# A change to a kernel

A Trainium2 kernel in raw Bass. Each change is traced through the code before it is run; then its result is given, and at the end why.

## The inputs

The reference program's inputs, by name, type and shape:

~~~text
x: float32 [32, 128, 512]
fside_16xSxS_0: float32 [16, 128, 128]
cond_64: float32 [32, 64]
mask_BxS_bk0: bool [32, 128]
mask_BxS_bf1: bool [32, 128]
L0_cond_g_in: float32 [512]
L0_cond_null_attn_bias: float32 [16]
L0_cond_Wq: float32 [512, 1024]
L0_cond_Wkv: float32 [512, 128]
L0_cond_Wo: float32 [1024, 512]
L0_cond_g_out: float32 [512]
L1_cond_g_norm: float32 [512]
L1_cond_Wq: float32 [512, 1024]
L1_cond_Wkv: float32 [512, 128]
L1_cond_q_scale: float32 [64]
L1_cond_k_scale: float32 [64]
L1_cond_null_attn_bias: float32 [16]
L1_cond_w0: float32 [1, 512]
L1_cond_b0: float32 [512]
L1_cond_g0: float32 [512]
L1_cond_w1: float32 [512, 512]
L1_cond_b1: float32 [512]
L1_cond_g1: float32 [512]
L1_cond_w2: float32 [512, 16]
L1_cond_b2: float32 [16]
L1_cond_Wout: float32 [1024, 512]
L1_cond_g_out: float32 [512]
~~~

## The kernel

This version passes the check below. Parts that the changes do not touch are left out, as marked.

~~~python
from contextlib import ExitStack
import concourse.bass as bass
from concourse import mybir
ALU = mybir.AluOpType
ACT = mybir.ActivationFunctionType
AX = mybir.AxisListType
F32 = mybir.dt.float32
F32R = mybir.dt.float32r
I32 = mybir.dt.int32
U8 = mybir.dt.uint8
P = 128
B = 32
D = 512
H = 16
DH = 64
INNER = H * DH
LAYERS = 2
N = LAYERS * B
KC = D // P
OC = INNER // P
QKV = INNER + 2 * DH
HALF = P // 2
LOW = P + 2
UP = HALF + 2
LOWS = 2 * LOW
GW = 2 * LOW + 2 * UP
PW = 2 * P + 2 * HALF
G = 4
HG = H // G
PARTS = [(0, 6), (6, 6), (12, 4)]
# ... lines 31 to 37 stand in the diff
    return t[:, LOWS:GW].rearrange("p (e j) -> p e j", e=2)
def block_columns(k):
    return (k * LOW, (k + 1) * LOW) if k < 2 else (LOWS + (k - 2) * UP, LOWS + (k - 1) * UP)
def part_columns(p):
    first, count = PARTS[p]
    return first * DH, QKV if p == len(PARTS) - 1 else (first + count) * DH
def count(m, d=0):
    layer, b = m
    return b + (layer * B + 1 + d)
def wait(e, sem, m, d=0, by=1):
# ... lines 48 to 50 left out
def wait_in_layer1(e, sem, m, d=0):
# ... lines 52 to 54 left out
def step_count(at):
    return count(at(3)) if at(3) is not None else count(at(-1), 4)
def is_item(m, layer, b):
    return isinstance(m[1], int) and m == (layer, b)
def opens_layer(m):
    return is_item(m, m[0], 0)
def item_of(n):
    return lambda d: ((n + d) // B, (n + d) % B) if 0 <= n + d < N else None
def stream(e, step, between=None):
    def straight(first, last):
        for n in range(first, last):
            if between:
                between(n)
            step(item_of(n))
    straight(0, FIRST)
    for layer in range(LAYERS):
        with e.Fori(FIRST, LAST + 1) as i:
            step(lambda d: (layer, i + d))
        straight(layer * B + LAST + 1, (layer + 1) * B + FIRST if layer + 1 < LAYERS else N + 2)
def build(nc, x, bias0, cond, mask0, mask1, g_in, null_bias, wq, wkv, wo, g_out, q_scale, k_scale,
          w0, b0, g0, w1, b1, g1, w2, b2, out):
    x_mid = nc.dram_tensor("x_mid", (B, P, D), F32, kind="Internal").ap()
    table = nc.dram_tensor("bias_table", (H, P, 2 * P), F32, kind="Internal").ap()
    x_of = [x, x_mid]
    out_of = [x_mid, out]
    with ExitStack() as ctx:
# ... lines 81 to 84 left out
        def sem(name):
            return ctx.enter_context(nc.semaphore(name))
        def sems(name, n):
            return [sem(f"{name}{i}") for i in range(n)]
        wq_h = sb("wq_h", [P, KC, QKV], F32R)
        wq_l = sb("wq_l", [P, KC, QKV], F32R)
        wo_h = sb("wo_h", [P, OC, D], F32R)
        wo_l = sb("wo_l", [P, OC, D], F32R)
        wq_raw = sb("wq_raw", [P, KC, QKV])
        wo_raw = sb("wo_raw", [P, OC, D])
        bias = sb("bias", [P, LAYERS, G, GW])
        causal = sb("causal", [P, P])
        causal_low = sb("causal_low", [P, P])
        causal_up = sb("causal_up", [P, HALF])
        mask = sb("mask", [P, LAYERS, B, P], U8)
        g_in_sb = sb("g_in_sb", [P, LAYERS, KC])
        g_out_sb = sb("g_out_sb", [P, LAYERS, D])
        null_bias_sb = sb("null_bias_sb", [P, LAYERS, H])
        null_k = sb("null_k", [P, DH])
        null_k_col = sb("null_k_col", [P, 1])
        qs_col = sb("qs_col", [P, 1])
        ks_col = sb("ks_col", [P, 1])
        null_kn = sb("null_kn", [P, LAYERS])
        null_v = sb("null_v", [P, DH])
# ... lines 109 to 114 left out
        minus_half = sb("minus_half", [P, 8])
        x_in = sb("x_in", [P, D])
        x_res = sb("x_res", [P, D])
        xn = sb("xn", [P, D])
        xt_h = sb("xt_h", [P, KC, P], F32R)
        xt_l = sb("xt_l", [P, KC, P], F32R)
# ... lines 121 to 128 left out
        ss = sb("ss", [P, H + 1])
        ssc = sb("ssc", [P, H + 1])
        rnorm = sb("rnorm", [P, H + 1])
# ... lines 132 to 140 left out
        neg_m = sb("neg_m", [P, H])
        esum = sb("esum", [P, H])
        rden = sb("rden", [P, H])
# ... lines 144 to 149 left out
        y_out = sb("y_out", [P, 2, D])
        y_t, x_out = y_out[:, 0, :], y_out[:, 1, :]
        w1_sb = sb("w1_sb", [P, KC, D])
        w2_sb = sb("w2_sb", [P, KC, H])
        b2_col = sb("b2_col", [H, 1])
        pos_i = sb("pos_i", [P, 1], I32)
        pos = sb("pos", [P, 1])
        table_sb = squares[0:H, 0:2 * P]
        g1_b = sb("g1_b", [P, D])
        row_of = lambda t: t[:, :, :].rearrange("p a j -> p (a j)")[:, 0:D]
        w0_b, b0_b, b1_b = row_of(p_raw), row_of(s_sb), wq_raw[:, 0, 0:D]
        g_b = [row_of(p_sb), g1_b[:, :]]
        net_moments = sb("net_moments", [P, 6])
        net_mean_var = sb("net_mean_var", [P, 2])
        net_var_eps = sb("net_var_eps", [P, 1])
        net_rstd = sb("net_rstd", [P, 1])
        net = y_out[:, 0, :]
        net_t = y_out[:, 1, :].rearrange("p (c t) -> p c t", c=KC)
        net_e = wq_raw[:, 1, 0:D]
        bank_s = [psum("bank_s0"), psum("bank_s1")]
        bank_p = psum("bank_p")
        bank_q = [psum("bank_q0"), psum("bank_q1")]
        bank_o = psum("bank_o")
        bank_t = psum("bank_t")
# ... lines 174 to 180 stand in the diff
        mask_loaded = sems("mask_loaded", LAYERS)
# ... lines 182 to 187 stand in the diff
        table_stored = sem("table_stored")
        bias1_loaded = sem("bias1_loaded")
        consts_ready = sem("consts_ready")
        causal_ready = sem("causal_ready")
        nk_step = sem("nk_step")
        nulls_placed = sem("nulls_placed")
        wq_h_ready = sems("wq_h_ready", 3)
        wq_ready = sems("wq_ready", 3)
        wo_h_ready = sem("wo_h_ready")
        wo_ready = sems("wo_ready", 2)
# ... lines 198 to 210 left out
        q_psum = sems("q_psum", 3)
        q_copied = sem("q_copied")
        squares_ready = sems("squares_ready", 3)
        q_sum = sems("q_sum", 3)
        q_clamp = sems("q_clamp", 3)
        q_norm = sems("q_norm", 3)
        q_done = sems("q_done", 3)
        qt_psum = sems("qt_psum", 2)
        qt_h_ready = sems("qt_h_ready", 2)
        qt_ready = sems("qt_ready", 2)
# ... lines 221 to 226 left out
        bias_ready = sems("bias_ready", G)
        s_psum = sems("s_psum", G)
        s_ready = sems("s_ready", G)
        neg_m_ready = sems("neg_m_ready", G)
        exp_ready = sems("exp_ready", G)
        rden_ready = sems("rden_ready", G)
        p_ready = sems("p_ready", G)
        pt_psum = sems("pt_psum", G)
        pt_h_ready = sems("pt_h_ready", G)
        pt_ready = sems("pt_ready", G)
        pv_psum = sems("pv_psum", 2)
        ot_h_ready = sems("ot_h_ready", 2)
        ot_ready = sems("ot_ready", 2)
        wo_half = sems("wo_half", 2)
# ... lines 241 to 247 left out
        (POS, PRE1, ST1, MV1, VE1, RSTD1, CEN1, GAIN1, EXP1, PLUS1, REC1, SILU1, TP1, TCOPY1,
         MM1, PRE2, ST2, MV2, VE2, RSTD2, CEN2, GAIN2, EXP2, PLUS2, REC2, SILU2, TP2, TCOPY2,
# ... lines 250 to 252 left out
        def _(e):
            def load_wq(layer):
                for p, (first, n) in enumerate(PARTS):
                    cols = slice(first * DH, (first + n) * DH)
                    e.dma_start(wq_raw[:, :, cols], wq[layer][:, cols].rearrange("(c p) n -> p c n", p=P))\
                        .then_inc(wq_loaded[p], 16)
                e.dma_start(wq_raw[:, :, INNER:QKV], wkv[layer].rearrange("(c p) n -> p c n", p=P))\
                    .then_inc(wq_loaded[2], 16)
            def load_wo(layer):
# ... lines 262 to 269 stand in the diff
                e.dma_start(dst, src).then_inc(net_loaded, 16)
            def load_x(m):
                e.dma_start(x_in[:, :], x_of[m[0]][m[1]]).then_inc(x_loaded, 16)
            def low_and_up(layer, pair):
                rows = slice(pair * HALF, (pair + 1) * HALF)
                groups = bias[rows, layer, :, :]
# ... lines 276 to 288 stand in the diff
            def load_bias1():
                line, head = 2 * P - 1, 2 * P * P
                for pair in range(2):
                    low, up = low_and_up(1, pair)
                    for dst, first, keys in ((low, HALF, P), (up, 0, HALF)):
                        for k in range(2):
                            shifted = bass.AP(table.tensor, (2 * pair + k) * head + first * line + P - 1,
                                              [[line, HALF], [HG * head, G], [1, keys]])
                            e.dma_start(dst[:, :, k, :], shifted).then_inc(bias1_loaded, 16)
            def step(at):
                if (m := at(-1)) is not None:
                    wait(e, x_out_ready, m, -1)
                    e.dma_start(x_res[:, :], x_of[m[0]][m[1]]).then_inc(res_loaded, 16)
                if (m := at(3)) is not None:
                    wait(e, xn_ready, m, -1)
# ... lines 304 to 334 stand in the diff
            net_load(w1_sb[:, :, :], w1.rearrange("(c p) n -> p c n", p=P))
            net_load(b1_b, row(b1).broadcast_to([P, D]))
            net_load(g_b[1], row(g1).broadcast_to([P, D]))
            net_load(w2_sb[:, :, :], w2.rearrange("(c p) n -> p c n", p=P))
            net_load(b2_col[:, :], b2.rearrange("(h a) -> h a", a=1))
            wait(e, xn_ready, (0, 1))
            load_x((0, 2))
# ... lines 342 to 348 stand in the diff
            e.memset(ident[:, :], 0.0).then_inc(consts_ready, 1)
            e.memset(minus_half[:, :], -0.5).then_inc(consts_ready, 1)
            e.iota(pos_i[:, :], pattern=[[0, 1]], base=P - 1, channel_multiplier=-1).then_inc(consts_ready, 1)
            e.wait_ge(consts_ready, 3)
            e.affine_select(out=ident[:, :], in_=ident[:, :], compare_op=ALU.not_equal, fill=1.0, base=0,
                            pattern=[[-1, P]], channel_multiplier=1).then_inc(consts_ready, 1)
            def row(v):
                return v.rearrange("(a n) -> a n", a=1)
# ... lines 357 to 362 stand in the diff
                    small(qs_col[rows, :], q_scale.rearrange("(d a) -> d a", a=1))
                    small(ks_col[rows, :], k_scale.rearrange("(d a) -> d a", a=1))
# ... lines 365 to 370 stand in the diff
            def net_deviation(ve):
                e.wait_ge(net_step, ve)
                e.tensor_tensor(net_rstd[:, :], net_var_eps[:, :], minus_half[:, 0:1], ALU.pow).then_inc(net_step, 1)
            def blocks_of(layer, rows):
                groups = bias[rows, layer, :, :]
                return [groups[:, :, 0:LOWS].rearrange("p g (e j) -> p g e j", e=2),
                        groups[:, :, LOWS:GW].rearrange("p g (e j) -> p g e j", e=2)]
            def causal_masks():
# ... lines 379 to 384 left out
                e.affine_select(out=causal_low[:, :], in_=causal_low[:, :], compare_op=ALU.is_ge, fill=-BIG,
                                base=HALF, pattern=[[-1, P]], channel_multiplier=1)
                e.affine_select(out=causal_up[:, :], in_=causal_up[:, :], compare_op=ALU.is_ge, fill=-BIG,
                                base=-HALF, pattern=[[-1, HALF]], channel_multiplier=1).then_inc(causal_ready, 1)
                e.wait_ge(causal_ready, 2)
                e.tensor_copy(causal_low[HALF:P, :], causal[HALF:P, :]).then_inc(causal_ready, 1)
                e.wait_ge(causal_ready, 3)
                e.tensor_copy(causal_up[0:HALF, :], causal[0:HALF, 0:HALF]).then_inc(causal_ready, 1)
                e.wait_ge(causal_ready, 4)
            def never_seen():
                e.memset(mask_row[:, 0:2], 0.0)
                for layer in range(LAYERS):
                    for blocks in blocks_of(layer, slice(0, P)):
                        last = e.memset(blocks[:, :, :, 1], -BIG)
                last.then_inc(nulls_placed, 1)
            def place_nulls(layer):
                placed = 4 * layer
                for pair in range(2):
                    rows = slice(pair * HALF, (pair + 1) * HALF)
                    of_pair = null_bias_sb[rows, layer, :].rearrange("p (g r e) -> p r g e", g=G, r=2)
                    for blocks in blocks_of(layer, rows):
                        placed += 1
                        e.wait_ge(nulls_placed, placed)
                        e.tensor_copy(blocks[:, :, :, 0], of_pair[:, pair, :, :]).then_inc(nulls_placed, 1)
                e.wait_ge(nulls_placed, placed + 1)
            def mask_bias0():
                e.wait_ge(bias0_loaded, 16 * BIAS_LOADS)
                e.wait_ge(causal_ready, 4)
                low, up = blocks_of(0, slice(0, P))
                for blocks, seen, keys in ((low, causal_low, P), (up, causal_up, HALF)):
                    keyed = blocks[:, :, :, 2:2 + keys]
                    for g in range(G):
                        last = e.tensor_tensor(keyed[:, g, :, :], keyed[:, g, :, :],
                                               seen[:, :].unsqueeze(1).broadcast_to([P, 2, keys]), ALU.add)
                last.then_inc(causal_ready, 1)
            def output_weights(layer, half):
                for c in range(4 * half, 4 * half + 4):
# ... lines 422 to 433 stand in the diff
                        e.wait_ge(causal_ready, 5)
                    else:
                        e.wait_ge(bias1_loaded, 16 * BIAS_LOADS)
                if g == 1:
                    wait(e, mask_ready, m)
                wait(e, s_ready[(g + 2) % G], m, -1 if g < 2 else 0)
                to, of = bias_g[:, g % 2, :], bias[:, m[0], g, :]
                e.tensor_tensor(low_blocks(to), low_blocks(of),
                                mask_row[:, :].unsqueeze(1).broadcast_to([P, 2, LOW]), ALU.add)
                e.tensor_tensor(up_blocks(to), up_blocks(of),
                                mask_row[:, 0:UP].unsqueeze(1).broadcast_to([P, 2, UP]), ALU.add)\
                    .then_inc(bias_ready[g], 1)
            def normalise(m, g):
# ... lines 447 to 449 left out
                e.tensor_tensor(to[:, 0:2 * P].rearrange("p (e j) -> p e j", e=2), low_blocks(of)[:, :, 2:LOW],
                                r[:, 0:2, :].broadcast_to([P, 2, P]), ALU.mult)
                e.tensor_tensor(to[:, 2 * P:PW].rearrange("p (e j) -> p e j", e=2), up_blocks(of)[:, :, 2:UP],
                                r[:, 2:4, :].broadcast_to([P, 2, HALF]), ALU.mult).then_inc(p_ready[g], 1)
            def norms(m, p):
# ... lines 455 to 463 left out
                e.tensor_tensor(rnorm[:, first:first + n], ssc[:, first:first + n], minus_half[:, 0:n], ALU.pow)\
                    .then_inc(q_norm[p], 1)
            def inverse_deviations(at):
                if at(3) is None and at(-1) is None:
                    return
                e.wait_ge(var_eps_done, step_count(at))
                e.tensor_tensor(rstd[:, :], var_eps[:, :], minus_half[:, 0:2], ALU.pow).then_inc(rstd_done, 1)
            def step(at):
                def on(d, stage, *which):
                    if at(d) is not None:
                        stage(at(d), *which)
                on(0, masked_bias, 3)
                on(0, normalise, 0)
                on(1, norms, 0)
                on(1, norms, 1)
# ... lines 479 to 511 stand in the diff
            def net_copy(tp, copy):
                e.wait_ge(net_step, tp)
                e.activation(net_t, bank_t[:, :].rearrange("p (c t) -> p c t", c=KC), ACT.Copy).then_inc(net_step, 1)
            def project_weights(layer, p):
# ... lines 516 to 522 stand in the diff
                    e.activation(wq_h[:, c, lo:hi], wq_raw[:, c, lo:hi], ACT.Copy, scale=g_in_sb[:, layer, c:c + 1])\
                        .then_inc(wq_h_ready[p], 1)
            def output_weights(layer, half):
                e.wait_ge(wo_loaded, 16 * (layer + 1))
                if layer:
                    e.wait_ge(wo_half[half], B)
                for c in range(4 * half, 4 * half + 4):
                    e.activation(wo_h[:, c, :], wo_raw[:, c, :], ACT.Copy).then_inc(wo_h_ready, 1)
            def split_xt(m):
                wait(e, xt_psum, m)
                wait(e, q_psum[2], m, -1)
                e.activation(xt_h[:, :, :], bank_t[:, :].rearrange("p (c t) -> p c t", c=KC), ACT.Copy)\
# ... lines 535 to 547 left out
            def split_qt(m, half):
                wait(e, qt_psum[half], m)
                wait(e, s_psum[2 * half + 1], m, -1)
                e.activation(qt_h[:, 2 * half:2 * half + 2, :, :],
                             bank_t[:, :].rearrange("p (g u t) -> p g u t", g=2, u=2),
                             ACT.Copy).then_inc(qt_h_ready[half], 1)
            def split_kt(m):
                wait(e, kt_psum, m)
                wait(e, s_psum[3], m, -1)
                for half in range(2):
                    r = slice(half * DH, (half + 1) * DH)
                    last = e.activation(kt_h[r, half, 2:LOW], bank_t[r, 0:P], ACT.Copy)
                last.then_inc(kt_h_ready, 1)
            def split_v(m):
# ... lines 562 to 565 left out
                for half in range(2):
                    r = slice(half * DH, (half + 1) * DH)
                    last = e.activation(v_h[r, 2, r], v_raw[0:HALF, :], ACT.Copy)
                last.then_inc(v_h_ready, 1)
            def exps(m, g):
                wait(e, neg_m_ready[g], m)
                wait(e, p_ready[(g + 2) % G], m, -1 if g < 2 else 0)
                for k in range(HG):
                    h = HG * g + k
                    lo, hi = block_columns(k)
                    last = e.activation(p_raw[:, g % 2, lo:hi], s_sb[:, g % 2, lo:hi], ACT.Exp,
                                        bias=neg_m[:, h:h + 1], accum_out=esum[:, h:h + 1])
# ... lines 578 to 582 left out
            def split_ot(m, half):
                wait(e, pv_psum[half], m)
                if is_item(m, 0, 0) and half == 0:
# ... lines 586 to 589 left out
            def step(at):
                def on(d, stage, *which):
                    if at(d) is not None:
                        stage(at(d), *which)
                on(1, split_xt)
                on(0, exps, 0)
                on(0, start_output, 0)
                on(1, q_out, 0)
                on(1, next_weights, 0)
                on(0, split_v)
                on(0, exps, 1)
                on(0, start_exp)
                on(1, q_out, 1)
# ... lines 603 to 615 stand in the diff
                on(0, split_pt, 2)
# ... lines 617 to 623 stand in the diff
                    output_weights(0, half)
            def start_exp(m):
                if is_item(m, 0, 1):
                    net_silu(GAIN2, EXP2)
            def start_copy(m, b, tp, copy):
                if is_item(m, 0, b):
                    net_copy(tp, copy)
            def next_output(m, half):
                if is_item(m, 0, B - 1):
                    output_weights(1, half)
            def next_weights(m, p):
                if is_item(m, 0, B - 1):
                    project_weights(1, p)
            first = (0, 0)
            project_weights(0, 0)
            split_xt(first)
            project_weights(0, 1)
            project_weights(0, 2)
# ... lines 642 to 650 stand in the diff
        def _(e):
            for t in (kt_h, kt_l):
                e.memset(t[:, :, :].bitcast(F32), 0.0)
            e.memset(mean_var[:, :, :], 0.0)
            e.memset(v_h[:, :, :].bitcast(F32), 0.0)
            e.memset(v_l[:, :, :].bitcast(F32), 0.0)
            def first_null():
                e.wait_ge(nulls_loaded, 16 * 3)
                e.tensor_scalar(null_kn[:, 0:1], null_k_col[:, :], DH ** -0.5, None, ALU.mult).then_inc(null_scaled, 1)
                e.wait_ge(null_scaled, 1)
            def null_squares():
# ... lines 662 to 667 left out
                e.scalar_tensor_tensor(out=ks_col[:, :], in0=ks_col[:, :], scalar=8.0, in1=null_k_col[:, :],
# ... lines 669 to 676 left out
            def project_weights(layer, p):
                first, n = PARTS[p]
                lo, hi = first * DH, QKV if p == 2 else (first + n) * DH
                if layer:
                    e.wait_ge(q_psum[p], B)
                for c in range(KC):
                    e.wait_ge(wq_h_ready[p], KC * layer + c + 1)
                    last = e.scalar_tensor_tensor(out=wq_l[:, c, lo:hi], in0=wq_raw[:, c, lo:hi],
                                                  scalar=g_in_sb[:, layer, c:c + 1],
# ... lines 686 to 688 left out
            def output_weights(layer, half):
                for c in range(4 * half, 4 * half + 4):
                    e.wait_ge(wo_h_ready, OC * layer + c + 1)
                    last = e.tensor_tensor(wo_l[:, c, :], wo_raw[:, c, :], wo_h[:, c, :].bitcast(F32), ALU.subtract)
                last.then_inc(wo_ready[half], 1)
            def net_stats(pre, st, mv):
                e.wait_ge(net_step, pre)
                e.bn_stats(net_moments[:, :], net).then_inc(net_step, 1)
# ... lines 697 to 700 left out
            def net_norm(rstd_step, cen, g):
                e.wait_ge(net_step, rstd_step)
                e.tensor_scalar(net, net, net_mean_var[:, 0:1], net_rstd[:, :], ALU.subtract, ALU.mult)\
                    .then_inc(net_step, 1)
                e.wait_ge(net_step, cen)
                e.tensor_tensor(net, net, g, ALU.mult).then_inc(net_step, 1)
            def net_silu(exp, plus, rec, quarters):
                if 0 in quarters:
                    e.wait_ge(net_step, exp)
                    e.tensor_scalar(net_e, net_e, 1.0, None, ALU.add).then_inc(net_step, 1)
                    e.wait_ge(net_step, plus)
                for k in quarters:
                    part = net_e[:, k * P:(k + 1) * P]
                    last = e.reciprocal(part, part)
                if 3 in quarters:
                    last.then_inc(net_step, 1)
                    e.wait_ge(net_step, rec)
                    e.tensor_tensor(net, net, net_e, ALU.mult).then_inc(net_step, 1)
            def net_first_layer():
# ... lines 720 to 722 left out
                e.scalar_tensor_tensor(out=net, in0=w0_b, scalar=pos[:, :], in1=b0_b, op0=ALU.mult, op1=ALU.add)\
                    .then_inc(net_step, 1)
                net_stats(PRE1, ST1, MV1)
            def net_second_layer(m):
                if is_item(m, 0, 0):
                    e.wait_ge(net_step, MM1)
                    e.wait_ge(net_loaded, 16 * NET_LOADS)
                    e.tensor_tensor(net, bank_y[:, :], b1_b, ALU.add).then_inc(net_step, 1)
                    net_stats(PRE2, ST2, MV2)
            def net_second_norm(m):
                if is_item(m, 0, 1):
                    net_norm(RSTD2, CEN2, g_b[1])
            def net_second_silu(m, quarters):
# ... lines 736 to 742 stand in the diff
                        .then_inc(net_step, 1)
            def x_stats(m):
                wait(e, x_loaded, m, by=16)
                e.bn_stats(moments[:, 0, :], x_in[:, :]).then_inc(x_moments, 1)
            def y_stats(m):
                wait(e, wo_half[1], m)
                e.bn_stats(moments[:, 1, :], bank_y[:, :]).then_inc(y_moments, 1)
            def means_variances(at):
                if at(3) is None and at(-1) is None:
                    return
                last = None
                for i, (d, stats) in enumerate(((3, x_moments), (-1, y_moments))):
                    if at(d) is not None:
                        wait(e, stats, at(d))
# ... lines 757 to 759 left out
                e.wait_ge(mean_var_done, step_count(at))
# ... lines 761 to 766 left out
            def split_xt(m):
                wait(e, xt_h_ready, m)
                e.tensor_tensor(xt_l[:, :, :], bank_t[:, :].rearrange("p (c t) -> p c t", c=KC),
# ... lines 770 to 778 left out
            def q_scale_out(m, p):
                first, n = PARTS[p]
                bank = bank_q[p % 2]
                if m[0] == 1:
                    wait_in_layer1(e, q_norm[p], m)
                    wait(e, qt_psum[1], m, -1)
                    last = e.tensor_tensor(
                        q_nat[:, first * DH:(first + n) * DH].rearrange("p (h d) -> p h d", h=n),
                        bank[:, 0:n * DH].rearrange("p (h d) -> p h d", h=n),
                        rnorm[:, first:first + n].unsqueeze(2).broadcast_to([P, n, DH]), ALU.mult)
                    if p < 2:
                        last.then_inc(q_done[p], 1)
                if p < 2:
                    return
                k0, v0 = n * DH, (n + 1) * DH
                k2 = bank[:, k0:v0].unsqueeze(1).broadcast_to([P, 2, DH])
                wait(e, kt_psum, m, -1)
                if m[0] == 0:
                    wait(e, q_copied, m)
                    e.tensor_scalar(k_nat[:, :, :], k2, DH ** -0.5, None, ALU.mult)
                else:
                    e.scalar_tensor_tensor(out=k_nat[:, :, :], in0=k2, scalar=rnorm[:, H:H + 1],
                                           in1=k_mul[:, :].unsqueeze(1).broadcast_to([P, 2, DH]),
                                           op0=ALU.mult, op1=ALU.mult)
                wait(e, v_ready, m, -1)
                e.tensor_tensor(v_raw[:, :], bank[:, v0:v0 + DH], null_v[:, :], ALU.subtract).then_inc(q_done[2], 1)
            def split_qt(m, half):
                wait(e, qt_h_ready[half], m)
                gs = slice(2 * half, 2 * half + 2)
                e.tensor_tensor(qt_l[:, gs, :, :], bank_t[:, :].rearrange("p (g u t) -> p g u t", g=2, u=2),
                                qt_h[:, gs, :, :].bitcast(F32), ALU.subtract).then_inc(qt_ready[half], 1)
            def split_kt(m):
                wait(e, kt_h_ready, m)
                for half in range(2):
                    r = slice(half * DH, (half + 1) * DH)
# ... lines 814 to 819 left out
            def null_key(layer):
                for half in range(2):
                    r = slice(half * DH, (half + 1) * DH)
# ... lines 823 to 825 left out
                for half in range(2):
                    r = slice(half * DH, (half + 1) * DH)
# ... lines 828 to 830 left out
            def split_v(m):
                wait(e, v_h_ready, m)
                for half in range(2):
                    r = slice(half * DH, (half + 1) * DH)
                    e.tensor_tensor(v_l[:, half, r], v_raw[:, :], v_h[:, half, r].bitcast(F32), ALU.subtract)
                for half in range(2):
                    r = slice(half * DH, (half + 1) * DH)
                    last = e.tensor_tensor(v_l[r, 2, r], v_raw[0:HALF, :], v_h[0:HALF, 0, 0:DH].bitcast(F32),
# ... lines 839 to 857 left out
            def sums(m, g):
                hs = slice(HG * g, HG * (g + 1))
                wait(e, exp_ready[g], m)
                e.reciprocal(rden[:, hs], esum[:, hs]).then_inc(rden_ready[g], 1)
# ... lines 862 to 865 left out
            def split_ot(m, half):
                cs = slice(4 * half, 4 * half + 4)
# ... lines 868 to 871 left out
            def y_center(m):
                if is_item(m, 0, 0):
                    e.wait_ge(g_out_loaded, 16 * LAYERS)
# ... lines 875 to 884 left out
            def step(at):
                def on(d, stage, *which):
                    if at(d) is not None:
                        stage(at(d), *which)
# ... lines 889 to 900 left out
                on(1, q_scale_out, 0)
# ... lines 902 to 909 left out
                on(1, q_scale_out, 1)
# ... lines 911 to 916 left out
                on(1, q_scale_out, 2)
                on(1, next_weights, 2)
                on(1, split_qt, 0)
                on(0, net_second_silu, [0, 1])
                on(0, split_pt, 1)
                on(0, start_output)
                on(-1, next_output, 0)
# ... lines 924 to 934 stand in the diff
                on(0, split_pt, 3)
                on(-1, next_output, 1)
            def start_output(m):
                if is_item(m, 0, 0):
                    output_weights(0, 0)
            def next_output(m, half):
                if is_item(m, 0, B - 1):
                    output_weights(1, half)
            def next_weights(m, p):
                if is_item(m, 0, B - 1):
                    project_weights(1, p)
            def between(n):
                if n == 1:
                    null_squares()
                if n == 2:
                    second_null()
            first, second, third = (0, 0), (0, 1), (0, 2)
            x_stats(first)
            means_variances(item_of(-3))
            ln_apply(first)
            project_weights(0, 0)
            split_xt(first)
            project_weights(0, 1)
            project_weights(0, 2)
            x_stats(second)
            means_variances(item_of(-2))
# ... lines 961 to 977 stand in the diff
            e.wait_ge(consts_ready, 4)
            def product(out, passes):
                for k, (a, b) in enumerate(passes):
                    last = e.matmul(out, a, b, start=(k == 0), stop=(k == len(passes) - 1))
                return last
            def net_transposes(silu, tp):
                e.wait_ge(net_step, silu)
                for c in range(KC):
                    last = e.transpose(bank_t[:, c * P:(c + 1) * P], net[:, c * P:(c + 1) * P], ident[:, :])
                last.then_inc(net_step, 1)
            def net_first_transposes(m):
                if is_item(m, 0, 0):
                    wait(e, xt_ready, m, 1)
                    net_transposes(SILU1, TP1)
            def net_product(m):
                if is_item(m, 0, 0):
                    e.wait_ge(net_step, TCOPY1)
# ... lines 995 to 1005 stand in the diff
                    e.wait_ge(net_step, TABLE)
            def transpose_x(m):
                wait(e, xn_ready, m)
                wait(e, kt_ready, m, -1)
                for c in range(KC):
                    last = e.transpose(bank_t[:, c * P:(c + 1) * P], xn[:, c * P:(c + 1) * P], ident[:, :])
                last.then_inc(xt_psum, 1)
            def project(m, p):
# ... lines 1014 to 1024 left out
                for c in range(KC):
# ... lines 1026 to 1045 left out
            def scores(m, g):
# ... lines 1047 to 1051 left out
                for u, cols, seen in ((1, slice(0, LOWS), LOW), (0, slice(LOWS, GW), UP)):
# ... lines 1053 to 1057 left out
            def transpose_p(m, g):
                wait(e, p_ready[g], m)
                wait(e, pt_ready[(g + 3) % G], m, -1 if g == 0 else 0)
                for k in range(PW // P):
                    cols = slice(k * P, (k + 1) * P)
                    last = e.transpose(bank_p[:, cols], p_sb[:, g % 2, cols], ident[:, :])
                last.then_inc(pt_psum[g], 1)
            def attend(m, half):
# ... lines 1066 to 1069 left out
                gs = slice(2 * half, 2 * half + 2)
                o = bank_o[:, :].rearrange("p (g r u i) -> p g r u i", g=2, r=2, u=2)
                def passes(k):
                    cols = slice(k * P, (k + 1) * P)
# ... lines 1074 to 1078 left out
            def output(m, c0, c1):
                if opens_layer(m) and c0 % 4 == 0:
                    e.wait_ge(wo_ready[c0 // 4], m[0] + 1)
                if is_item(m, 0, 0) and c0 == 0:
# ... lines 1083 to 1093 left out
            def step(at):
                def on(d, stage, *which):
                    if at(d) is not None:
                        stage(at(d), *which)
# ... lines 1098 to 1129 left out
            stream(e, step)
# ... lines 1131 to 1135 left out
def kernel(**inputs):
# ... lines 1137 to 1146 left out
    out = nc.dram_tensor("out_x", (B, P, D), F32, kind="ExternalOutput").ap()
# ... lines 1148 to 1156 left out
~~~

## The check

Each version is built for the chip and then run in the instruction-level simulator with its race detector on. The run must end, and the outputs must be finite and agree with the reference within bounds. A version can fail by a data race, a semaphore race, a deadlock, NaN or inf, wrong values, a read of memory that it has not written, or a refusal by the build. The simulator fills memory that was never written with NaN and refuses most reads of bytes that still belong to an earlier tile.

## Change 1, to the kernel above

~~~diff
--- before.py
+++ after.py
@@ -31,7 +31,7 @@
 EPS = 1e-5
 TINY = 1e-24
 BIG = 1e38
-FIRST, LAST = 3, B - 4
+FIRST, LAST = 4, B - 4
 def low_blocks(t):
     return t[:, 0:LOWS].rearrange("p (e j) -> p e j", e=2)
 def up_blocks(t):
@@ -174,7 +174,7 @@
         bank_y = psum("bank_y")
         wq_loaded = sems("wq_loaded", 3)
         wo_loaded = sem("wo_loaded")
-        g_in_loaded = sem("g_in_loaded")
+        g_in_loaded = sems("g_in_loaded", LAYERS)
         nulls_loaded = sem("nulls_loaded")
         null_bias_loaded = sem("null_bias_loaded")
         small_loaded = sem("small_loaded")
@@ -182,6 +182,7 @@
         g_out_loaded = sem("g_out_loaded")
         net_rows_loaded = sem("net_rows_loaded")
         null_scaled = sem("null_scaled")
+        act_warm = sem("act_warm")
         null_col = sem("null_col")
         bias0_loaded = sem("bias0_loaded")
         net_loaded = sem("net_loaded")
@@ -262,8 +263,6 @@
                 e.dma_start(wo_raw[:, :, :], wo[layer].rearrange("(c p) n -> p c n", p=P)).then_inc(wo_loaded, 16)
             def row(v):
                 return v.rearrange("(a n) -> a n", a=1)
-            def null(dst, src):
-                e.dma_start(dst, src).then_inc(nulls_loaded, 16)
             def net_row(dst, src):
                 e.dma_start(dst, row(src).broadcast_to([P, D])).then_inc(net_rows_loaded, 16)
             def net_load(dst, src):
@@ -276,13 +275,12 @@
                 low = groups[:, :, 0:LOWS].rearrange("p g (e j) -> p g e j", e=2)[:, :, :, 2:LOW]
                 up = groups[:, :, LOWS:GW].rearrange("p g (e j) -> p g e j", e=2)[:, :, :, 2:UP]
                 return low, up
-            def load_bias0():
+            def load_bias0(pair):
                 heads = bias0.rearrange("(g r e) i j -> r i g e j", g=G, r=2)
-                for pair in range(2):
-                    low, up = low_and_up(0, pair)
-                    for k in range(2):
-                        e.dma_start(low[:, :, k, :], heads[pair, HALF:P, :, k, :]).then_inc(bias0_loaded, 16)
-                        e.dma_start(up[:, :, k, :], heads[pair, 0:HALF, :, k, 0:HALF]).then_inc(bias0_loaded, 16)
+                low, up = low_and_up(0, pair)
+                for k in range(2):
+                    e.dma_start(low[:, :, k, :], heads[pair, HALF:P, :, k, :]).then_inc(bias0_loaded, 16)
+                    e.dma_start(up[:, :, k, :], heads[pair, 0:HALF, :, k, 0:HALF]).then_inc(bias0_loaded, 16)
             def load_mask(layer):
                 m = (mask0, mask1)[layer].rearrange("(a b) s -> a b s", a=1)
                 e.dma_start(mask[:, layer, :, :], m.broadcast_to([P, B, P])).then_inc(mask_loaded[layer], 16)
@@ -304,31 +302,33 @@
                     if m[0] == 1:
                         e.wait_ge(x_stored, (m[1] + 1) * 16)
                     load_x(m)
+                if (m := at(0)) is not None:
+                    bulk(m)
                 if (m := at(-1)) is not None:
                     wait(e, x_out_ready, m)
                     e.dma_start(out_of[m[0]][m[1]], x_out).then_inc(x_stored, 16)
-            def between(n):
-                if n == 2:
+            def bulk(m):
+                if is_item(m, 0, 3):
                     e.wait_ge(net_step, TABLE)
                     e.dma_start(table, table_sb.unsqueeze(1).broadcast_to([H, P, 2 * P])).then_inc(table_stored, 16)
+                if is_item(m, 0, B - 3):
                     load_wq(1)
+                if is_item(m, 0, B - 2):
+                    e.wait_ge(table_stored, 16)
+                    load_bias1()
+                if is_item(m, 0, B - 1):
                     for half in range(2):
                         e.wait_ge(wo_ready[half], 1)
                     load_wo(1)
-                    e.wait_ge(table_stored, 16)
-                    load_bias1()
             load_x((0, 0))
             load_wq(0)
-            for half in range(2):
-                rows = slice(half * DH, (half + 1) * DH)
-                null(null_k_col[rows, :], cond[0:1, :].rearrange("a d -> d a"))
-            null(null_v[:, :], cond[1:2, :].broadcast_to([P, DH]))
-            load_bias0()
-            load_mask(0)
+            for dst, src in ((w0_b, w0[0]), (b0_b, b0), (g_b[0], g0)):
+                net_row(dst, src)
+            load_bias0(0)
             wait(e, xn_ready, (0, 0))
             load_x((0, 1))
-            for dst, src in ((w0_b, w0[0]), (b0_b, b0), (g_b[0], g0)):
-                net_row(dst, src)
+            load_bias0(1)
+            load_mask(0)
             load_wo(0)
             for p in range(3):
                 e.wait_ge(wq_ready[p], 1)
@@ -342,7 +342,7 @@
             for layer in range(LAYERS):
                 e.dma_start(g_out_sb[:, layer, :], row(g_out[layer]).broadcast_to([P, D])).then_inc(g_out_loaded, 16)
             load_mask(1)
-            stream(e, step, between)
+            stream(e, step)
             e.wait_ge(x_stored, 16 * N)
         @block.gpsimd
         def _(e):
@@ -357,6 +357,9 @@
             def small(dst, src):
                 e.dma_start(dst, src).then_inc(small_loaded, 16)
             def load_small():
+                for layer in range(LAYERS):
+                    e.dma_start(null_bias_sb[:, layer, :], row(null_bias[layer]).broadcast_to([P, H]))\
+                        .then_inc(null_bias_loaded, 16)
                 for half in range(2):
                     rows = slice(half * DH, (half + 1) * DH)
                     small(null_v_col[rows, :], cond[1:2, :].rearrange("a d -> d a"))
@@ -365,6 +368,8 @@
                 small(null_k[:, :], cond[0:1, :].broadcast_to([P, DH]))
                 small(qs[:, :], row(q_scale).broadcast_to([P, DH]))
                 small(k_mul[:, :], row(k_scale).broadcast_to([P, DH]))
+                e.dma_start(g_in_sb[:, 1, :], g_in[1].rearrange("(c p) -> p c", p=P),
+                            allow_slow_non_contiguous=True).then_inc(g_in_loaded[1], 16)
             def null_norm():
                 e.wait_ge(nk_step, 4)
                 e.tensor_tensor(nk_ss[:, 1:2], nk_ss[:, 0:1], minus_half[:, 0:1], ALU.pow).then_inc(nk_step, 1)
@@ -422,12 +427,14 @@
                     e.wait_ge(wo_h_ready, OC * layer + c + 1)
                     last = e.tensor_tensor(wo_l[:, c, :], wo_raw[:, c, :], wo_h[:, c, :].bitcast(F32), ALU.subtract)
                 last.then_inc(wo_ready[half], 1)
+            def start_output(m):
+                if is_item(m, 0, 0):
+                    output_weights(0, 1)
             def between(n):
                 if n == 1:
-                    output_weights(0, 1)
                     net_deviation(VE2)
+                if n == 2:
                     null_norm()
-                    place_nulls(1)
             def masked_bias(m, g):
                 if opens_layer(m):
                     if m[0] == 0:
@@ -479,33 +486,40 @@
                 on(0, normalise, 1)
                 on(1, norms, 2)
                 on(0, normalise, 2)
+                on(0, start_output)
                 on(0, normalise, 3)
                 on(1, masked_bias, 1)
                 on(1, masked_bias, 0)
                 inverse_deviations(at)
                 on(1, masked_bias, 2)
-            never_seen()
             causal_masks()
             inverse_deviations(item_of(-3))
+            load_small()
+            never_seen()
+            e.wait_ge(null_bias_loaded, 16 * LAYERS)
+            place_nulls(0)
+            place_nulls(1)
             mask_bias0()
             inverse_deviations(item_of(-2))
+            masked_bias((0, 0), 1)
             net_deviation(VE1)
-            e.wait_ge(null_bias_loaded, 16 * LAYERS)
-            place_nulls(0)
-            for g in (1, 0, 2):
-                masked_bias((0, 0), g)
-            load_small()
+            masked_bias((0, 0), 0)
+            masked_bias((0, 0), 2)
             inverse_deviations(item_of(-1))
             stream(e, step, between)
         @block.scalar
         def _(e):
-            for layer in range(LAYERS):
+            def load_g_in(layer):
                 e.dma_start(g_in_sb[:, layer, :], g_in[layer].rearrange("(c p) -> p c", p=P),
-                            allow_slow_non_contiguous=True).then_inc(g_in_loaded, 16)
-            for layer in range(LAYERS):
-                e.dma_start(null_bias_sb[:, layer, :],
-                            null_bias[layer].rearrange("(a n) -> a n", a=1).broadcast_to([P, H]))\
-                    .then_inc(null_bias_loaded, 16)
+                            allow_slow_non_contiguous=True).then_inc(g_in_loaded[layer], 16)
+            load_g_in(0)
+            for half in range(2):
+                rows = slice(half * DH, (half + 1) * DH)
+                e.dma_start(null_k_col[rows, :], cond[0:1, :].rearrange("a d -> d a")).then_inc(nulls_loaded, 16)
+            e.dma_start(null_v[:, :], cond[1:2, :].broadcast_to([P, DH])).then_inc(nulls_loaded, 16)
+            e.wait_ge(consts_ready, 4)
+            e.activation(esum[:, 0:1], minus_half[:, 0:1], ACT.Exp).then_inc(act_warm, 1)
+            e.wait_ge(act_warm, 1)
             def net_silu(gain, exp):
                 e.wait_ge(net_step, gain)
                 e.activation(net_e, net, ACT.Exp, scale=-1.0).then_inc(net_step, 1)
@@ -516,7 +530,7 @@
                 first, n = PARTS[p]
                 lo, hi = first * DH, QKV if p == 2 else (first + n) * DH
                 e.wait_ge(wq_loaded[p], 16 * WQ_LOADS[p] * (layer + 1))
-                e.wait_ge(g_in_loaded, 16 * LAYERS)
+                e.wait_ge(g_in_loaded[layer], 16)
                 if layer:
                     e.wait_ge(q_psum[p], B)
                 for c in range(KC):
@@ -603,13 +617,13 @@
                 on(1, start_copy, 1, TP1, TCOPY1)
                 on(1, next_weights, 1)
                 on(0, exps, 2)
+                on(0, start_output, 1)
                 on(0, split_pt, 0)
                 on(1, q_out, 2)
                 on(1, next_weights, 2)
                 on(-1, split_ot, 1)
                 on(1, split_qt, 0)
                 on(0, exps, 3)
-                on(0, start_output, 1)
                 on(0, split_pt, 1)
                 on(-1, next_output, 0)
                 on(1, split_qt, 1)
@@ -617,7 +631,7 @@
                 on(1, split_kt)
                 on(0, split_ot, 0)
                 on(0, split_pt, 3)
-                on(1, start_copy, 2, TP2, TCOPY2)
+                on(0, start_copy, 2, TP2, TCOPY2)
                 on(-1, next_output, 1)
             def start_output(m, half):
                 if is_item(m, 0, 0):
@@ -642,9 +656,9 @@
             q_out(first, 0)
             q_out(first, 1)
             q_out(first, 2)
-            net_silu(GAIN1, EXP1)
             split_qt(first, 0)
             split_qt(first, 1)
+            net_silu(GAIN1, EXP1)
             split_kt(first)
             stream(e, step)
         @block.vector
@@ -736,7 +750,7 @@
                 if is_item(m, 0, 1):
                     net_silu(EXP2, PLUS2, REC2, quarters)
             def net_table(m):
-                if is_item(m, 0, 2):
+                if is_item(m, 0, 3):
                     e.wait_ge(net_step, MM2)
                     e.memset(table_sb[:, P:2 * P], -BIG)
                     e.tensor_scalar(table_sb[:, 0:P], bank_t[0:H, 0:P], b2_col[:, :], None, ALU.add)\
@@ -924,11 +938,10 @@
                 on(3, x_stats)
                 on(0, sums, 3)
                 on(1, split_qt, 1)
-                on(0, net_second_silu, [2])
                 on(0, split_pt, 2)
                 on(-1, y_stats)
                 on(1, split_kt)
-                on(0, net_second_silu, [3])
+                on(-1, net_second_silu, [2, 3])
                 on(0, net_second_layer)
                 means_variances(at)
                 on(0, split_ot, 0)
@@ -961,17 +974,16 @@
             take_mask(first)
             net_first_layer()
             first_null()
+            q_scale_out(first, 2)
             ln_apply(second)
-            q_scale_out(first, 2)
+            split_qt(first, 0)
             net_norm(RSTD1, CEN1, g_b[0])
-            split_qt(first, 0)
+            split_qt(first, 1)
             net_silu(EXP1, PLUS1, REC1, [0])
-            split_qt(first, 1)
-            net_silu(EXP1, PLUS1, REC1, [1])
             split_kt(first)
             x_stats(third)
             means_variances(item_of(-1))
-            net_silu(EXP1, PLUS1, REC1, [2, 3])
+            net_silu(EXP1, PLUS1, REC1, [1, 2, 3])
             stream(e, step, between)
         @block.tensor
         def _(e):
@@ -995,11 +1007,11 @@
                     e.wait_ge(net_loaded, 16 * NET_LOADS)
                     product(bank_y[:, :], [(net_t[:, c, :], w1_sb[:, c, :]) for c in range(KC)]).then_inc(net_step, 1)
             def net_second_transposes(m):
-                if is_item(m, 0, 1):
+                if is_item(m, 0, 2):
                     wait(e, kt_ready, m, 1)
                     net_transposes(SILU2, TP2)
             def net_table(m):
-                if is_item(m, 0, 2):
+                if is_item(m, 0, 3):
                     e.wait_ge(net_step, TCOPY2)
                     product(bank_t[0:H, 0:P], [(w2_sb[:, c, :], net_t[:, c, :]) for c in range(KC)])\
                         .then_inc(net_step, 1)
~~~

### Trace

1. The diff, in order:
   - `FIRST` goes from 3 to 4, which touches every stream.
   - `g_in_loaded` becomes two semaphores, and `act_warm` is new.
   - Sync: `null` is removed, `load_bias0` is split by pair, `bulk(m)` replaces `between`, and the opening loads are reordered.
   - Gpsimd: `load_small` adds the `null_bias_sb` and layer-1 `g_in_sb` loads. `output_weights(0, 1)` moves to step 0, `null_norm` to n == 2, and `place_nulls(1)` to the prologue.
   - Scalar: it loads the null rows and runs a warm-up Exp into `esum[:, 0:1]`. `start_output` moves, the second `start_copy` becomes d = 0, and `net_silu(GAIN1, EXP1)` moves.
   - Vector: `net_table` moves to item 3, quarters 2 and 3 of the second silu move to `on(-1, ...)`, and the prologue is reordered.
   - Tensor: `net_second_transposes` moves to item 2 and `net_table` to item 3. Both use `bank_t`.

2. Stream bounds. Straight steps are n = 0..3, `Fori(4, 29)` gives 4..28, and straight steps 29..35 follow. Layer 1 loops 4..28 and then runs 61..65. `bulk` tests items 3, 29, 30 and 31, all in straight steps. `is_item` needs an int, so a skipped item inside the loop would be silent, but none falls there. Closed.

3. Can `place_nulls(1)` hang in the prologue? `never_seen` gives `nulls_placed` 1. Layer 0 waits 1, 2, 3, 4 and then 5. Layer 1 starts from placed = 4, waits 5..8 and then 9. The four copies per layer supply these values. `null_bias_loaded` reaches 32 from two loads issued before the wait. Closed.

4. Warm-up. `e.wait_ge(consts_ready, 4)` covers `minus_half`. The write to `esum[:, 0:1]` precedes `exps` on the same engine, and `e.wait_ge(act_warm, 1)` closes it. `nulls_loaded` still receives 3 × 16: two columns and `null_v`.

5. Layer-1 gains. `g_in_loaded[1]` gets 16 from gpsimd, and scalar waits `g_in_loaded[layer]`. Vector reads `g_in_sb` after `wq_h_ready`, which follows scalar's wait. Closed.

6. Does gpsimd's `output_weights(0, 1)` in step 0 hang? It waits `wo_h_ready` 5..8. Scalar issues half 1 after `exps` 2 of item 0, which waits `p_ready[0]` from `normalise` 0. Gpsimd has passed that, and normalise 3 is not needed. Closed.

7. Prologue order. `masked_bias((0, 0), 1)` waits `mask_ready` before `net_deviation(VE1)`. Vector calls `take_mask(first)` before `net_first_layer()`, and sync loads the mask after `xn_ready` of item 0, which vector posts earlier. Closed.

8. Late bulk loads. `wq_raw` is reloaded at step 29. Scalar uses it for layer 1 through `on(1, next_weights, ...)` at step 30, behind `wq_loaded`. `load_bias1` comes at step 30 after `table_stored`, and gpsimd waits `16 * BIAS_LOADS`. `load_wo(1)` waits both `wo_ready`. Closed.

9. The bias network, by step. Quarters 0 and 1 of `net_second_silu` for item 1 run in step 1. Quarters 2 and 3 are now `on(-1, ...)` for item 1, so step 2. Only quarter 3 performs `e.tensor_tensor(net, net, net_e, ALU.mult)`. The transposes for item 2 wait `kt_ready` of item 3, which `on(1, split_kt)` makes in step 2. Copy TP2 is `on(0, start_copy, 2, ...)`, also step 2. Everything therefore moves one step later than before. The `net_step` producers still precede their consumers, and sync asks for TABLE in step 3.

10. Do `net` and `net_t` have that extra step? The declarations are `y_t, x_out = y_out[:, 0, :], y_out[:, 1, :]`, `net = y_out[:, 0, :]`, and `net_t = y_out[:, 1, :]` rearranged. The network thus lives in the output staging buffers of the items. Item 0 needs those buffers too.

11. When does item 0 need them? `y_stats` reads the single `bank_y` in step n for item n−1. In step 2 it handles item 1, and it stands before the moved silu line. The remaining use of item 0's `bank_y` must finish before item 1 overwrites that bank, hence before `y_stats` of item 1. The body of `y_center` and the vector calls for the output tail are left out, so their exact place and waits are not visible. The name `y_t` marks its destination. The last straight range ends at `N + 2`, so the last n is N+1 and no stage can lie later than d = −2. The output of item 0 is therefore written by step 2.

12. In the old order silu and transposes ended in step 1, so step 2 could take `y_t`. Now `net` must survive through item 0's y stage. If that stage writes `y_t`, the multiply for SILU2 works on item 0's output and the layer-1 table is wrong.

13. Now `net_t`. `x_out` of item 0 is read by sync's DMA: `wait(e, x_out_ready, m)` and then `e.dma_start(out_of[m[0]][m[1]], x_out).then_inc(x_stored, 16)`. In step 2 scalar's `net_copy` writes the same bytes after only `e.wait_ge(net_step, tp)`. Does the TP2 chain contain the store's completion? TP2 follows SILU2 and `kt_ready`. Vector may have seen a later x load from sync. The Trainium skill's page on DMA says that completion is not FIFO per issuing engine, and that only a wait for the full semaphore count shows completion. Sync's visible layer-0 steps have no `x_stored` wait, and item 1's output, which could need one, is not in the printed chain to TP2. The scalar write and the DMA read may stay unordered.

14. Could a hidden guard save it? A guard on item 0's output that waits for TP2 or TABLE would hold vector before the silu that produces them, which is a hang. Without one, the corruption stands, and perhaps the race. Neither is a pass.

15. Remaining places. Quarters `[1, 2, 3]` of the first silu follow quarter 0 on vector, and PLUS1 was already awaited. `null_norm` at n == 2 precedes step 2 and waits `nk_step` 4, fed by vector's `null_squares` at n == 1. Closed.

16. Weighing. The prologue and the bulk loads hold. The fault is the lifetime of `y_out`: the network is delayed one step into the time when item 0's result passes through both halves. The first reportable form should be the scalar write of `net_t` against the store of `x_out`, if the two are unordered. Wrong bias-table values lie behind it, and a hang is possible if an unseen guard exists. The forecast is a data race.

Verdict before the run: it fails with a data race (chance of passing: 17 in 100).

### Result

The version deadlocked.

~~~text
DeadlockException: Deadlock detected!
simulate(): machine quiescent with 11 timeline(s) still parked — deadlock:
  Core 0: DVE waits for PL, PL waits for DVE.
  The program has branches, so an instruction said to be still to come may never run.
  Core 0: DVE is stuck at I-2505 (TensorTensor, kernel.py:689): nk_step (Sem122) is 4 and must be >= 5. PL I-413 (TensorTensor, kernel.py:375) would add 1, but comes 2 instructions after I-410, where PL is stuck; 1 more instruction would add to it.
  Core 0: PL is stuck at I-410 (TensorTensor, kernel.py:448): s_ready0 (Sem185) is 2 and must be >= 3. DVE I-2512 (TensorTensor, kernel.py:865) would add 1, but comes 4 instructions after I-2505, where DVE is stuck; 13 more instructions would add to it.
  Core 0: SP is stuck at I-91 (DMACopy, kernel.py:309): x_out_ready (Sem226) is 0 and must be >= 1. DVE I-2543 (TensorScalarPtr, kernel.py:897) would add 1, but comes 23 instructions after I-2505, where DVE is stuck; 15 more instructions would add to it.
  Core 0: PE is stuck at I-4393 (EventSemaphore, j
~~~

## Trying a fix

The message (cut inside the PE line) shows a DVE-PL cycle. DVE, likely in `second_null()` before step 2, needs `nk_step` 5. Only PL's `null_norm` gives it, now at `n == 2`, behind step 1's `on(1, masked_bias, 2)`. That stage, for item 2, waits `s_ready0` 3, which DVE posts four instructions beyond its stop. The line `if n == 2:` sets it off. `null_norm` must run before PL's step 1; its input, `nk_step` 4, has arrived.

A second lifetime slip is mended too. The SP line puts item 0's `x_out_ready` 23 instructions past DVE's stop, in step 2, likely before the late silu quarters. Item 0's tail then overwrites `net` and `net_t`, both halves of `y_out`. In this patch, which keeps `net` and `net_t` in `y_out`, the second network therefore finishes its silu, transposes and copy in step 1.

~~~diff
--- before.py
+++ after.py
@@ -434,5 +434,4 @@
                 if n == 1:
                     net_deviation(VE2)
-                if n == 2:
                     null_norm()
             def masked_bias(m, g):
@@ -632,5 +631,5 @@
                 on(0, split_ot, 0)
                 on(0, split_pt, 3)
-                on(0, start_copy, 2, TP2, TCOPY2)
+                on(1, start_copy, 2, TP2, TCOPY2)
                 on(-1, next_output, 1)
             def start_output(m, half):
@@ -751,5 +750,5 @@
                     net_silu(EXP2, PLUS2, REC2, quarters)
             def net_table(m):
-                if is_item(m, 0, 3):
+                if is_item(m, 0, 2):
                     e.wait_ge(net_step, MM2)
                     e.memset(table_sb[:, P:2 * P], -BIG)
@@ -942,5 +941,5 @@
                 on(-1, y_stats)
                 on(1, split_kt)
-                on(-1, net_second_silu, [2, 3])
+                on(0, net_second_silu, [2, 3])
                 on(0, net_second_layer)
                 means_variances(at)
@@ -1008,9 +1007,9 @@
                     product(bank_y[:, :], [(net_t[:, c, :], w1_sb[:, c, :]) for c in range(KC)]).then_inc(net_step, 1)
             def net_second_transposes(m):
-                if is_item(m, 0, 2):
+                if is_item(m, 0, 1):
                     wait(e, kt_ready, m, 1)
                     net_transposes(SILU2, TP2)
             def net_table(m):
-                if is_item(m, 0, 3):
+                if is_item(m, 0, 2):
                     e.wait_ge(net_step, TCOPY2)
                     product(bank_t[0:H, 0:P], [(w2_sb[:, c, :], net_t[:, c, :]) for c in range(KC)])\
~~~

`null_norm` again runs where `nk_step` 4 comes from `null_squares` before step 1, so the printed cycle is gone. The silu, the second transposes, copy and table share their passing steps again, before item 0's tail takes `y_out`; no count changes. The table store stays at item 3, after TABLE. The risks left are the later wait for `table_stored`, whose source shares `squares`, and left-out lines met by the reordered prologue and late bulk loads. A pass is more likely than not. Chance of passing: 70 in 100.

The patched version passed the check.

The run confirms that the deadlock is gone; the patched version was not run on a chip. The patch cures the cycle, but gives up two postponements: `null_norm` at `n == 2` and the later second network. "`null_norm` must run before PL's step 1" is too strong: `second_null` at `n == 3` would also open the cycle. "Only PL's `null_norm` gives it" goes beyond the message, which counts one more adder. The `y_out` hunks rest on left-out lines and were not tested alone.

## Why change 1 failed

The rule is the code's: two in-order queues may not each stand at a wait whose missing increment comes behind the other's wait. Before the change, gpsimd ran `null_norm()` ahead of its step 1, and its input came from vector's `null_squares()` ahead of vector's step 1, so neither queue needed work behind its own wait.

The second rule, for `y_out`, is that a buffer may be lent only until its owner's next write; no run showed a breach of it.

A chip would hang as well: these are plain semaphore waits in straight steps, and the Trainium skill's page on debugging hangs lists unsatisfiable dependencies as a cause.

The trace in hindsight. Step 15 went wrong: "`null_norm` at n == 2 precedes step 2 and waits `nk_step` 4 ... Closed." It checked only what `null_norm` consumes. It never asked who needs its own `.then_inc(nk_step, 1)`, nor what gpsimd has to pass in step 1 before reaching it.

The printed vector `between` calls `second_null()` at `n == 2`, the likely consumer. In `masked_bias` the wait has d = 0 for g = 2, so gpsimd's step 1, which calls it for item 2, needs a score result of that item. Vector's own line for it is left out, but scalar's printed `on(0, exps, 0)` handles item 2 in step 2, a sign of where the result is made.

Steps 11 to 14 put a `y_out` race first. The message supports the overlap of lifetimes, but the deadlock came before any such race could be reported. The patched version takes the network's delay back in the same run, so its pass does not prove the race either. Step 16, which ranked the race first, falls with step 15.

To carry over. When a one-off stage moves to a later step on one engine, find the consumer of its increment on the other engine, and check that no wait in the steps now ahead of the stage needs work that the consumer's engine does only after that consumer.
